# Finer loads for the last full group of adjacency rows, with the ScalarE queue relaying load completion to the TensorE loop through one counting semaphore

A Trainium2 kernel in raw Bass, reviewed for correctness before it was run.

## The reference

~~~python
import numpy as np
import jax
import jax.numpy as jnp
def _softmax(x, axis=-1):
    return jax.nn.softmax(x, axis=axis)
def _gelu(x):
    return jax.nn.gelu(x, approximate=True)
def _silu(x):
    return jax.nn.silu(x)
def _sigmoid(x):
    return jax.nn.sigmoid(x)
def _layernorm(x, axis=-1, eps=1e-05):
    m = jnp.mean(x, axis=axis, keepdims=True)
    v = jnp.var(x, axis=axis, keepdims=True)
    return (x - m) / jnp.sqrt(v + eps)
def _scatter_add(tgt, idx, src, axis=0):
    return tgt.at[idx].add(src)
def _segment_sum(src, seg, n):
    return jax.ops.segment_sum(src, seg, n)
kernel_name = 'mk_adj_resnorm_d1_adj_r2_46d33d'
def setup_inputs(seed: int=0):
    np.random.seed(seed)
    _w = jnp.asarray
    def _rec_inputs():
        import jax
        import jax.numpy as jnp
        _gk = jax.random.key(seed)
        x = -0.000929 + 1 * jax.random.normal(jax.random.fold_in(_gk, 1), (8192, 64), jnp.float32)
        _a = jax.random.bernoulli(jax.random.fold_in(_gk, 2), 0.000488281, (8192, 8192))
        _a = jnp.logical_or(_a, jnp.swapaxes(_a, -1, -2))
        _a = jnp.logical_or(_a, jnp.eye(8192, dtype=bool))
        _af = _a.astype(jnp.float32)
        _af = _af * jax.random.uniform(jax.random.fold_in(_gk, 3), (8192, 8192), jnp.float32, 0.05, 1)
        adj = _af
        return (x, adj)
    x, adj = _rec_inputs()
    def _L0_gnn_setup():
        import jax, jax.numpy as jnp
        import numpy as np
        P_DROP = 0.1
        key = jax.random.key(seed)
        k1, k2, k3 = jax.random.split(key, 3)
        N, D = (8192, 64)
        x = jax.random.normal(k1, (N, D), dtype=jnp.float32)
        adj = jax.random.uniform(k2, (N, N), dtype=jnp.float32)
        u = jax.random.uniform(k3, (N, D), dtype=jnp.float32)
        return {'x': x, 'adj': adj, 'u': u}
    _L0_gnn_all = _L0_gnn_setup()
    _L0_gnn_in = {k: v for k, v in _L0_gnn_all.items() if k in ('u',)}
    del _L0_gnn_all
    return {'x': x, 'adj': adj, 'L0_gnn_u': _L0_gnn_in['u']}
def reference(x, adj, L0_gnn_u):
    import jax
    import jax.numpy as jnp
    def _L0_gnn_ref(x, adj, u):
        import jax, jax.numpy as jnp
        import numpy as np
        P_DROP = 0.1
        keep = (u >= P_DROP).astype(x.dtype)
        x_drop = x * keep / (1.0 - P_DROP)
        return jnp.matmul(adj, x_drop)
    x = _layernorm(x + _L0_gnn_ref(x, adj, L0_gnn_u), axis=-1)
    return x
_drawn_inputs = setup_inputs
def setup_inputs(seed=0):
    import zlib
    import numpy as np
    out = dict(_drawn_inputs(seed))
    spreads = {}
    factors = {}
    for name, (base, spread) in spreads.items():
        noise = np.random.default_rng([zlib.crc32(name.encode()), seed]).standard_normal(out[name].shape)
        drawn = base * np.exp(spread * noise) if base else spread * noise
        out[name] = jnp.asarray(drawn.astype(out[name].dtype))
    for name, factor in factors.items():
        out[name] = (out[name] * factor).astype(out[name].dtype)
    return out
~~~

## The kernel before

This version passed the check below.

~~~python
import concourse.bass as bass
from concourse import mybir
from contextlib import ExitStack
N = 8192
D = 64
P = 128
KT = N // P
P_DROP = 0.1
EPS = 1e-5
R = 5
FULL = 12
TILE = R * P
SLOT_TILES = [24, 24, 16]
SLOT_FIRST = [sum(SLOT_TILES[:s]) for s in range(len(SLOT_TILES))]
SLOTS = len(SLOT_TILES)
MAIN = FULL * SLOTS
RING = KT * TILE
COLS = TILE // 2
SPLIT = TILE // COLS
TAIL = [(3, [24, 16, 10, 8, 6]), (1, [20, 18, 14, 8, 4])]
LAST = len(TAIL) - 1
FIRST_ROW = [FULL * R + sum(rows for rows, _ in TAIL[:n]) for n in range(len(TAIL))]
FIRST_PIECE = [sum(len(tiles) for _, tiles in TAIL[:n]) for n in range(len(TAIL))]
X_PARTS = 4
PART = KT * D // X_PARTS
PT = KT // X_PARTS
assert FULL * R + sum(rows for rows, _ in TAIL) == KT
assert all(sum(tiles) == KT for _, tiles in TAIL) and sum(SLOT_TILES) == KT
def pieces(n):
    rows, tiles = TAIL[n]
    at = sum(TAIL[m][0] for m in range(n)) * KT * P
    out = []
    for i, count in enumerate(tiles):
        before = sum(tiles[:i])
        out.append((before, count, at + before * rows * P, count * rows * P))
    return out
def build(nc: bass.Bass, xu: bass.AP, adj: bass.AP, out: bass.AP):
    fp32 = mybir.dt.float32
    ALU = mybir.AluOpType
    ACT = mybir.ActivationFunctionType
    out_rows = out.rearrange("(p t) d -> p (t d)", p=P)
    adj_main = adj[0:FULL * P * RING].rearrange("(g c) -> g c", g=FULL)
    def slot_block(s):
        first, width = SLOT_FIRST[s] * TILE * P, SLOT_TILES[s] * TILE * P
        return adj_main[:, first:first + width].rearrange("g (p c) -> g p c", p=P)
    def tail_block(start, width):
        first = (FULL * RING + start) * P
        return adj[first:first + width * P].rearrange("(p c) -> p c", p=P)
    with ExitStack() as ctx:
        def sb(name, shape):
            return ctx.enter_context(nc.sbuf_tensor(name, shape, fp32))
        def sem(name):
            return ctx.enter_context(nc.semaphore(name))
        def ps(name, cols):
            return ctx.enter_context(nc.psum_tensor(name, [P, cols], fp32))
        adj_ring = sb("adj_ring", [P, RING])
        x_and_u = sb("x_and_u", [P, 2 * KT * D])
        x_nat = x_and_u[:, 0:KT * D]
        x_drop = x_and_u[:, KT * D:2 * KT * D]
        normed = x_nat
        identity = sb("identity", [P, P])
        twofold = sb("twofold", [P, D])
        eps = sb("eps", [P, 1])
        acc_sb = sb("acc_sb", [P, TILE])
        summed = sb("summed", [P, R * D])
        stats = sb("stats", [P, R, 6])
        gap = sb("gap", [P, R])
        within = sb("within", [P, R])
        between = sb("between", [P, R])
        squares = sb("squares", [P, R])
        twice_mean = sb("twice_mean", [P, R])
        mean = sb("mean", [P, R])
        std = sb("std", [P, R])
        rstd = sb("rstd", [P, R])
        mean_var = sb("mean_var", [P, 2])
        acc = [ps(f"acc{b}", 512) for b in range(SPLIT)]
        tail_acc = [ps(f"tail_acc{n}", 512) for n in range(len(TAIL))]
        back = ps("back", 512)
        final = ps("final", 512)
        x_loaded = sem("x_loaded")
        chunk_loaded = [sem(f"chunk_loaded{s}") for s in range(SLOTS)]
        piece_loaded = [[sem(f"piece_loaded{n}_{i}") for i in range(len(tiles))]
                        for n, (_, tiles) in enumerate(TAIL)]
        adj_used = sem("adj_used")
        kept_ready = sem("kept_ready")
        drop_ready = sem("drop_ready")
        zeros_ready = sem("zeros_ready")
        identity_ready = sem("identity_ready")
        twofold_ready = sem("twofold_ready")
        acc_copied = sem("acc_copied")
        back_ready = sem("back_ready")
        sum_ready = sem("sum_ready")
        stats_ready = sem("stats_ready")
        gap_ready = sem("gap_ready")
        parts_ready = sem("parts_ready")
        between_ready = sem("between_ready")
        squares_ready = sem("squares_ready")
        eps_ready = sem("eps_ready")
        std_ready = sem("std_ready")
        rstd_ready = sem("rstd_ready")
        normed_ready = sem("normed_ready")
        final_ready = sem("final_ready")
        final_stats = sem("final_stats")
        final_var = sem("final_var")
        out_stored = sem("out_stored")
        block = ctx.enter_context(nc.Block())
        @block.sync
        def _(sp):
            def load(s, group):
                first, width = SLOT_FIRST[s] * TILE, SLOT_TILES[s] * TILE
                sp.dma_start(adj_ring[:, first:first + width], slot_block(s)[group]).then_inc(chunk_loaded[s], 16)
            sp.dma_start(x_and_u[:], xu).then_inc(x_loaded, 16)
            for s in range(SLOTS):
                load(s, 0)
            with sp.Fori(1, FULL) as group:
                for s in range(SLOTS):
                    sp.wait_ge(adj_used, (group - 1) * SLOTS + s + 1)
                    load(s, group)
            for n in range(len(TAIL)):
                for i, (_, _, at, width) in enumerate(pieces(n)):
                    slot = sum(at + width > first * TILE for first in SLOT_FIRST)
                    sp.wait_ge(adj_used, MAIN - SLOTS + slot)
                    sp.dma_start(adj_ring[:, at:at + width], tail_block(at, width)).then_inc(piece_loaded[n][i], 16)
            sp.wait_ge(normed_ready, FULL)
            cols = slice(0, FULL * R * D)
            sp.dma_start(out_rows[:, cols], normed[:, cols]).then_inc(out_stored, 16)
            sp.wait_ge(normed_ready, FULL + LAST)
            cols = slice(FULL * R * D, (KT - 1) * D)
            sp.dma_start(out_rows[:, cols], normed[:, cols]).then_inc(out_stored, 16)
        @block.gpsimd
        def _(pool):
            nc.gpsimd.memset(eps[:], EPS).then_inc(eps_ready, 1)
            nc.gpsimd.memset(identity[:], 0.0).then_inc(zeros_ready, 1)
            pool.wait_ge(zeros_ready, 1)
            nc.gpsimd.affine_select(out=identity[:], in_=identity[:], compare_op=ALU.not_equal, fill=1.0,
                                    base=0, pattern=[[-1, P]], channel_multiplier=1).then_inc(identity_ready, 1)
            pool.wait_ge(identity_ready, 1)
            nc.gpsimd.tensor_tensor(twofold[:], identity[:, 0:D], identity[:, D:P], ALU.add).then_inc(twofold_ready, 1)
        @block.scalar
        def _(act):
            def root(n, rows):
                act.wait_ge(squares_ready, n + 1)
                nc.scalar.activation(std[:, 0:rows], squares[:, 0:rows], ACT.Sqrt, scale=1.0 / D,
                                     bias=eps[:]).then_inc(std_ready, 1)
            act.wait_ge(eps_ready, 1)
            with act.Fori(0, FULL) as g:
                root(g, R)
            for n in range(LAST):
                root(FULL + n, TAIL[n][0])
            act.wait_ge(final_var, 1)
            nc.scalar.activation(std[:, 0:1], mean_var[:, 1:2], ACT.Sqrt, bias=eps[:]).then_inc(std_ready, 1)
            act.wait_ge(normed_ready, FULL + LAST + 1)
            cols = slice((KT - 1) * D, KT * D)
            act.dma_start(out_rows[:, cols], normed[:, cols]).then_inc(out_stored, 16)
            act.wait_ge(out_stored, 16 * 3)
        @block.tensor
        def _(pe):
            def product(into, cols, at, t):
                h = t % 2
                return nc.tensor.matmul(into[h * D:(h + 1) * D, 0:cols], x_drop[:, t * D:(t + 1) * D],
                                        adj_ring[:, at:at + cols], start=(t < 2), stop=(t >= KT - 2))
            def turn_back(rows, done):
                pe.wait_ge(acc_copied, done + 1)
                for r in range(rows):
                    last = nc.tensor.matmul(back[:, r * D:(r + 1) * D], acc_sb[:, r * P:(r + 1) * P], twofold[:],
                                            start=True, stop=True)
                last.then_inc(back_ready, 1)
            pe.wait_ge(twofold_ready, 1)
            with pe.Fori(0, FULL) as g:
                for s in range(SLOTS):
                    pe.wait_ge(chunk_loaded[s], (g + 1) * 16)
                    for pair in range(SLOT_FIRST[s], SLOT_FIRST[s] + SLOT_TILES[s], 2):
                        if pair % PT == 0:
                            pe.wait_ge(drop_ready, pair // PT + 1)
                        for b in range(SPLIT):
                            for t in (pair, pair + 1):
                                last = product(acc[b], COLS, t * TILE + b * COLS, t)
                    last.then_inc(adj_used, 1)
                turn_back(R, g)
            for n, (rows, _) in enumerate(TAIL):
                for i, (before, count, at, _) in enumerate(pieces(n)):
                    pe.wait_ge(piece_loaded[n][i], 16)
                    for t in range(before, before + count):
                        col = at + (t - before) * rows * P
                        last = product(tail_acc[n], rows * P, col, t)
                    last.then_inc(adj_used, 1)
                    if n == LAST and i == 0:
                        turn_back(TAIL[n - 1][0], FULL + n - 1)
                        nc.tensor.matmul(final[:, 0:D], identity[:], x_nat[:, (KT - 1) * D:KT * D],
                                         start=True, stop=False)
            pe.wait_ge(acc_copied, FULL + LAST + 1)
            nc.tensor.matmul(final[:, 0:D], acc_sb[:, 0:P], twofold[:], start=False, stop=True).then_inc(final_ready, 1)
        @block.vector
        def _(dve):
            def take(into, cols, used):
                dve.wait_ge(adj_used, used)
                for b, part in enumerate(into):
                    last = nc.vector.tensor_copy(acc_sb[:, b * cols:(b + 1) * cols], part[:, 0:cols])
                last.then_inc(acc_copied, 1)
            def normalise(n, row, rows):
                dve.wait_ge(back_ready, n + 1)
                nc.vector.tensor_tensor(summed[:, 0:rows * D], back[:, 0:rows * D], x_nat[:, bass.ds(row * D, rows * D)],
                                        ALU.add).then_inc(sum_ready, 1)
                dve.wait_ge(sum_ready, n + 1)
                for r in range(rows):
                    last = nc.vector.bn_stats(stats[:, r, :], summed[:, r * D:(r + 1) * D])
                last.then_inc(stats_ready, 1)
                m0, q0, m1, q1 = (stats[:, 0:rows, i] for i in (1, 2, 4, 5))
                dve.wait_ge(stats_ready, n + 1)
                nc.vector.tensor_tensor(gap[:, 0:rows], m0, m1, ALU.subtract).then_inc(gap_ready, 1)
                nc.vector.tensor_tensor(within[:, 0:rows], q0, q1, ALU.add)
                nc.vector.tensor_tensor(twice_mean[:, 0:rows], m0, m1, ALU.add).then_inc(parts_ready, 1)
                dve.wait_ge(gap_ready, n + 1)
                nc.vector.scalar_tensor_tensor(out=between[:, 0:rows], in0=gap[:, 0:rows], scalar=D / 4,
                                               in1=gap[:, 0:rows], op0=ALU.mult, op1=ALU.mult
                                               ).then_inc(between_ready, 1)
                dve.wait_ge(parts_ready, n + 1)
                nc.vector.tensor_scalar(mean[:, 0:rows], twice_mean[:, 0:rows], 0.5, None, ALU.mult)
                dve.wait_ge(between_ready, n + 1)
                nc.vector.tensor_tensor(squares[:, 0:rows], within[:, 0:rows], between[:, 0:rows],
                                        ALU.add).then_inc(squares_ready, 1)
                dve.wait_ge(std_ready, n + 1)
                nc.vector.reciprocal(rstd[:, 0:rows], std[:, 0:rows]).then_inc(rstd_ready, 1)
                dve.wait_ge(rstd_ready, n + 1)
                for r in range(rows):
                    last = nc.vector.tensor_scalar(normed[:, bass.ds((row + r) * D, D)], summed[:, r * D:(r + 1) * D],
                                                   mean[:, r:r + 1], rstd[:, r:r + 1],
                                                   ALU.subtract, ALU.mult)
                last.then_inc(normed_ready, 1)
                dve.wait_ge(normed_ready, n + 1)
            dve.wait_ge(x_loaded, 16)
            for i in range(X_PARTS):
                cols = slice(i * PART, (i + 1) * PART)
                nc.vector.scalar_tensor_tensor(out=x_drop[:, cols], in0=x_drop[:, cols], scalar=P_DROP,
                                               in1=x_nat[:, cols], op0=ALU.is_ge, op1=ALU.mult
                                               ).then_inc(kept_ready, 1)
                dve.wait_ge(kept_ready, i + 1)
                nc.vector.tensor_scalar(x_drop[:, cols], x_drop[:, cols], 1.0 / (1.0 - P_DROP), None,
                                        ALU.mult).then_inc(drop_ready, 1)
            with dve.Fori(0, FULL) as g:
                take(acc, COLS, (g + 1) * SLOTS)
                normalise(g, g * R, R)
            for n in range(LAST):
                rows = TAIL[n][0]
                take([tail_acc[n]], rows * P, MAIN + FIRST_PIECE[n] + len(TAIL[n][1]))
                normalise(FULL + n, FIRST_ROW[n], rows)
            take([tail_acc[LAST]], P, MAIN + FIRST_PIECE[LAST] + len(TAIL[LAST][1]))
            dve.wait_ge(final_ready, 1)
            nc.vector.bn_stats(stats[:, 0, :], final[:, 0:D]).then_inc(final_stats, 1)
            dve.wait_ge(final_stats, 1)
            nc.vector.bn_aggr(mean_var[:], stats[:, 0, :]).then_inc(final_var, 1)
            dve.wait_ge(std_ready, FULL + LAST + 1)
            nc.vector.reciprocal(rstd[:, 0:1], std[:, 0:1]).then_inc(rstd_ready, 1)
            dve.wait_ge(rstd_ready, FULL + LAST + 1)
            nc.vector.tensor_scalar(normed[:, (KT - 1) * D:KT * D], final[:, 0:D], mean_var[:, 0:1], rstd[:, 0:1],
                                    ALU.subtract, ALU.mult).then_inc(normed_ready, 1)
def kernel(x, adj, L0_gnn_u):
    import numpy as np
    import concourse.bacc as bacc
    from concourse.bass_utils import run_bass_kernel_spmd
    x, adj, u = np.asarray(x), np.asarray(adj), np.asarray(L0_gnn_u)
    by_row = adj.reshape(P, KT, P, KT).transpose(1, 3, 2, 0)
    blocks = np.empty(N * N, adj.dtype)
    def put(first, row, rows, before, count):
        part = by_row[row:row + rows, before:before + count].transpose(2, 1, 0, 3)
        blocks[first:first + part.size].reshape(part.shape)[...] = part
    for g in range(FULL):
        for s, (before, count) in enumerate(zip(SLOT_FIRST, SLOT_TILES)):
            put((g * RING + before * TILE) * P, g * R, R, before, count)
    for n, (rows, _) in enumerate(TAIL):
        for before, count, at, _ in pieces(n):
            put((FULL * RING + at) * P, FIRST_ROW[n], rows, before, count)
    x_and_u = np.concatenate([x.reshape(P, KT * D), u.reshape(P, KT * D)], axis=1)
    arrays = {"xu": x_and_u, "adj_blocks": blocks}
    nc = bacc.Bacc("TRN2", target_bir_lowering=False, num_devices=1)
    args = [nc.dram_tensor(name, a.shape, mybir.dt.from_np(a.dtype), kind="ExternalInput").ap()
            for name, a in arrays.items()]
    out = nc.dram_tensor("out", (N, D), mybir.dt.float32, kind="ExternalOutput").ap()
    build(nc, *args, out)
    r = run_bass_kernel_spmd(nc, [arrays], core_ids=[0])
    return r.results[0]["out"]
~~~

## The change

The last of the twelve full row groups is now loaded in four pieces of 24, 20, 12 and 8 tiles, so that its products can start and finish closer to the end of the load. The matmul loop must keep one body for all groups, so ScalarE waits on each load's own semaphore and counts `tiles_ready` up by the number of wait points that the load covers. TensorE waits on that single counter at the union of both tile splittings. The square roots on ScalarE move between these relays, and the host packs the last group to match the new pieces.

~~~diff
--- before.py
+++ after.py
@@ -12,8 +12,11 @@
 TILE = R * P
 SLOT_TILES = [24, 24, 16]
 SLOT_FIRST = [sum(SLOT_TILES[:s]) for s in range(len(SLOT_TILES))]
 SLOTS = len(SLOT_TILES)
+LAST_TILES = [24, 20, 12, 8]
+LAST_FIRST = [sum(LAST_TILES[:i]) for i in range(len(LAST_TILES))]
+WAITS = sorted(set(SLOT_FIRST + LAST_FIRST))
 MAIN = FULL * SLOTS
 RING = KT * TILE
 COLS = TILE // 2
 SPLIT = TILE // COLS
@@ -24,9 +27,9 @@
 X_PARTS = 4
 PART = KT * D // X_PARTS
 PT = KT // X_PARTS
 assert FULL * R + sum(rows for rows, _ in TAIL) == KT
-assert all(sum(tiles) == KT for _, tiles in TAIL) and sum(SLOT_TILES) == KT
+assert all(sum(tiles) == KT for _, tiles in TAIL) and sum(SLOT_TILES) == sum(LAST_TILES) == KT
 def pieces(n):
     rows, tiles = TAIL[n]
     at = sum(TAIL[m][0] for m in range(n)) * KT * P
     out = []
@@ -38,14 +41,14 @@
     fp32 = mybir.dt.float32
     ALU = mybir.AluOpType
     ACT = mybir.ActivationFunctionType
     out_rows = out.rearrange("(p t) d -> p (t d)", p=P)
-    adj_main = adj[0:FULL * P * RING].rearrange("(g c) -> g c", g=FULL)
+    adj_main = adj[0:(FULL - 1) * P * RING].rearrange("(g c) -> g c", g=FULL - 1)
     def slot_block(s):
         first, width = SLOT_FIRST[s] * TILE * P, SLOT_TILES[s] * TILE * P
         return adj_main[:, first:first + width].rearrange("g (p c) -> g p c", p=P)
-    def tail_block(start, width):
-        first = (FULL * RING + start) * P
+    def block_of(group, start, width):
+        first = (group * RING + start) * P
         return adj[first:first + width * P].rearrange("(p c) -> p c", p=P)
     with ExitStack() as ctx:
         def sb(name, shape):
             return ctx.enter_context(nc.sbuf_tensor(name, shape, fp32))
@@ -78,8 +81,10 @@
         back = ps("back", 512)
         final = ps("final", 512)
         x_loaded = sem("x_loaded")
         chunk_loaded = [sem(f"chunk_loaded{s}") for s in range(SLOTS)]
+        last_loaded = [sem(f"last_loaded{i}") for i in range(len(LAST_TILES))]
+        tiles_ready = sem("tiles_ready")
         piece_loaded = [[sem(f"piece_loaded{n}_{i}") for i in range(len(tiles))]
                         for n, (_, tiles) in enumerate(TAIL)]
         adj_used = sem("adj_used")
         kept_ready = sem("kept_ready")
@@ -111,17 +116,22 @@
                 sp.dma_start(adj_ring[:, first:first + width], slot_block(s)[group]).then_inc(chunk_loaded[s], 16)
             sp.dma_start(x_and_u[:], xu).then_inc(x_loaded, 16)
             for s in range(SLOTS):
                 load(s, 0)
-            with sp.Fori(1, FULL) as group:
+            with sp.Fori(1, FULL - 1) as group:
                 for s in range(SLOTS):
                     sp.wait_ge(adj_used, (group - 1) * SLOTS + s + 1)
                     load(s, group)
+            for i, (before, count) in enumerate(zip(LAST_FIRST, LAST_TILES)):
+                at, width = before * TILE, count * TILE
+                slot = sum(at + width > first * TILE for first in SLOT_FIRST)
+                sp.wait_ge(adj_used, MAIN - 2 * SLOTS + slot)
+                sp.dma_start(adj_ring[:, at:at + width], block_of(FULL - 1, at, width)).then_inc(last_loaded[i], 16)
             for n in range(len(TAIL)):
                 for i, (_, _, at, width) in enumerate(pieces(n)):
                     slot = sum(at + width > first * TILE for first in SLOT_FIRST)
                     sp.wait_ge(adj_used, MAIN - SLOTS + slot)
-                    sp.dma_start(adj_ring[:, at:at + width], tail_block(at, width)).then_inc(piece_loaded[n][i], 16)
+                    sp.dma_start(adj_ring[:, at:at + width], block_of(FULL, at, width)).then_inc(piece_loaded[n][i], 16)
             sp.wait_ge(normed_ready, FULL)
             cols = slice(0, FULL * R * D)
             sp.dma_start(out_rows[:, cols], normed[:, cols]).then_inc(out_stored, 16)
             sp.wait_ge(normed_ready, FULL + LAST)
@@ -141,11 +151,27 @@
             def root(n, rows):
                 act.wait_ge(squares_ready, n + 1)
                 nc.scalar.activation(std[:, 0:rows], squares[:, 0:rows], ACT.Sqrt, scale=1.0 / D,
                                      bias=eps[:]).then_inc(std_ready, 1)
+            def tell(before, count):
+                stretches = sum(before <= first < before + count for first in WAITS)
+                act.sem_inc(tiles_ready, stretches)
             act.wait_ge(eps_ready, 1)
-            with act.Fori(0, FULL) as g:
-                root(g, R)
+            for s in range(SLOTS):
+                act.wait_ge(chunk_loaded[s], 16)
+                tell(SLOT_FIRST[s], SLOT_TILES[s])
+            with act.Fori(1, FULL - 1) as g:
+                for s in range(SLOTS):
+                    act.wait_ge(chunk_loaded[s], (g + 1) * 16)
+                    tell(SLOT_FIRST[s], SLOT_TILES[s])
+                    if s == 0:
+                        root(g - 1, R)
+            for i in range(len(LAST_TILES)):
+                act.wait_ge(last_loaded[i], 16)
+                tell(LAST_FIRST[i], LAST_TILES[i])
+                if i == 0:
+                    root(FULL - 2, R)
+            root(FULL - 1, R)
             for n in range(LAST):
                 root(FULL + n, TAIL[n][0])
             act.wait_ge(final_var, 1)
             nc.scalar.activation(std[:, 0:1], mean_var[:, 1:2], ACT.Sqrt, bias=eps[:]).then_inc(std_ready, 1)
@@ -167,10 +193,11 @@
                 last.then_inc(back_ready, 1)
             pe.wait_ge(twofold_ready, 1)
             with pe.Fori(0, FULL) as g:
                 for s in range(SLOTS):
-                    pe.wait_ge(chunk_loaded[s], (g + 1) * 16)
                     for pair in range(SLOT_FIRST[s], SLOT_FIRST[s] + SLOT_TILES[s], 2):
+                        if pair in WAITS:
+                            pe.wait_ge(tiles_ready, g * len(WAITS) + WAITS.index(pair) + 1)
                         if pair % PT == 0:
                             pe.wait_ge(drop_ready, pair // PT + 1)
                         for b in range(SPLIT):
                             for t in (pair, pair + 1):
@@ -264,9 +291,11 @@
     def put(first, row, rows, before, count):
         part = by_row[row:row + rows, before:before + count].transpose(2, 1, 0, 3)
         blocks[first:first + part.size].reshape(part.shape)[...] = part
     for g in range(FULL):
-        for s, (before, count) in enumerate(zip(SLOT_FIRST, SLOT_TILES)):
+        tiles = SLOT_TILES if g < FULL - 1 else LAST_TILES
+        for i, count in enumerate(tiles):
+            before = sum(tiles[:i])
             put((g * RING + before * TILE) * P, g * R, R, before, count)
     for n, (rows, _) in enumerate(TAIL):
         for before, count, at, _ in pieces(n):
             put((FULL * RING + at) * P, FIRST_ROW[n], rows, before, count)
~~~

## The check

The check is the build for the chip, then a run in the instruction-level simulator with its race detector on. The run must end, and the outputs must be finite and agree with the reference within bounds. The ways it can end:

A. it passes
B. a data race: two accesses to the same memory (SBUF, PSUM or DRAM) that nothing orders, a PSUM bank conflict among them
C. a semaphore race: a wait that different increments can meet, or an increment or clear that is not ordered with a wait and can change what the wait sees
D. deadlock or hang: instructions wait on each other for ever, whether the build finds the cycle, the simulator stops, or the run times out
E. NaN or inf turns up in an output or on the way
F. wrong values: finite, but they differ from the reference by more than the check allows
G. a read of memory that was never written or still holds another tile's data, or an access out of bounds
H. the build refuses the kernel: no space, an operand or instruction that the hardware rules do not allow, or a check of the builder such as low-precision accumulation
I. the chip stops the program with an error

## The review, before the run

**Counts on `tiles_ready`.** `SLOT_FIRST` is [0, 24, 48] and `LAST_FIRST` is [0, 24, 44, 56], so `WAITS` is [0, 24, 44, 48, 56].
- For an ordinary group, `tell` adds 1 for tiles 0–23, 2 for 24–47 and 2 for 48–63: five in all.
- For the last group it adds 1, 1, 2 and 1, again five.
- TensorE waits for `g * len(WAITS) + WAITS.index(pair) + 1`. In the last group the base is 55, and the counter goes 56, 57, 59, 60.
- The wait at tile 44 needs 58 and is met only by the third piece, which holds tiles 44–55. The wait at 48 needs 59 and the wait at 56 needs 60.
- In ordinary groups the waits at 24 and 44 are both met by the one +2. No wait is met before its data has landed.
- All wait points are even, so `range(..., 2)` reaches each of them.
- ScalarE is the only incrementer and works in program order, so no other increment can stand in.

**Relay ordering.** `act.wait_ge(chunk_loaded[s], ...)` precedes `act.sem_inc(tiles_ready, stretches)` on the same sequencer. The increment reports a DMA that has been waited for, not an engine instruction in flight. The rule against trailing increments on the Trainium skill page "PSUM — Partial Sum Buffer" is therefore not broken. Each load wait is for the full multiple of 16. The next DMA on the same semaphore needs `adj_used`, which follows TensorE's wait, which follows ScalarE's wait. Two loads thus never share a semaphore in flight.

**Ring reuse.** The last-group loads wait for `MAIN - 2 * SLOTS + slot`, that is 31, 32, 33 and 33.
- Group 10 raises `adj_used` to 31, 32 and 33 as it leaves its slots.
- Piece 2 covers tiles 44–55 and straddles two slots; its wait of 33 covers both.
- Tail loads wait for 34 to 36, when group 11 has left its slots. TensorE still raises `adj_used` three times in that group, so the DVE counts in `take` hold.

**Deadlock.** This place deserves the least trust, because ScalarE now serves both loads and roots.
- In trip g it waits for chunk 0 of group g, tells, then runs `root(g - 1, R)`, which needs `squares_ready >= g`.
- That needs TensorE to finish group g-1 and `turn_back`. All five tells of group g-1 were given before trip g.
- It also needs DVE to be past `normalise(g-2)`, whose root ran in trip g-1.
- Chunk 0 of group g needs only group g-1's slot 0, which needs `turn_back` of g-2. The DVE work before that needs `root(g-3)`, already done.
- While ScalarE sits in the root, TensorE can run slot 0 of group g and then wait. The awaited `turn_back(g-1)` comes earlier on TensorE, so no cycle closes.
- At the end, `root(FULL - 2, R)` follows the first piece, and `root(FULL - 1, R)` follows all tells.
- Roots run 0, 1–9 from the loop's remaining trips, then 10, 11 and tail 12: each exactly once.

**Bounds and layout.** `adj_main` has eleven groups and is indexed 0 to 10. `block_of(FULL - 1, at, width)` starts at `(11 * RING + at) * P`, matching `put((g * RING + before * TILE) * P, ...)` with `LAST_TILES`. Both sides are partition-major per piece. `block_of(FULL, ...)` equals the old `tail_block`. Pieces sum to 64 tiles.

**Other buffers.** `std` and `squares` keep their handshake through `squares_ready` and `std_ready`. PSUM accumulation, `start`/`stop` flags, normalisation and output stores are untouched. SBUF use is unchanged, and five more semaphores are taken. Numerics are the same products in the same order.

**Remaining doubt.** `sem_inc` with an amount of 2 on ScalarE is new here. The builder could object, or the race detector could fail to carry order through a sequencer increment. Nothing in the code suggests either.

A 0.89, B 0.03, C 0.02, D 0.02, E 0.00, F 0.01, G 0.00, H 0.03, I 0.00.

Forecast: A

## The result

The version passed the check. It also gave the right result on a Trainium2 chip.

## An earlier try

An earlier version of this change failed with a data race:

~~~text
RaceCondition: Single-core race (core 0)
WRITE(told) without proper synchronization with prior op WRITE(told) which is Pool instruction #10, but this WRITE is only synchronized with Pool instructions through #8.
Prior Instruction I-143 :  PL Memset wait:S[chunk_loaded0]>=R[Pool_tmp_140] out=[dt.float32@told_set:[[1, 128], [1, 1]]] mode=Const constant=0  update:S[tiles_ready]++1
Current Instruction I-145 :  PL Memset out=[dt.float32@told_set:[[1, 128], [1, 1]]] mode=Const constant=0  update:S[tiles_ready]+=2
~~~

From that version to this one:

~~~diff
--- before.py
+++ after.py
@@ -63,7 +63,6 @@
         normed = x_nat
         identity = sb("identity", [P, P])
         twofold = sb("twofold", [P, D])
-        told = sb("told", [P, 1])
         eps = sb("eps", [P, 1])
         acc_sb = sb("acc_sb", [P, TILE])
         summed = sb("summed", [P, R * D])
@@ -147,25 +146,31 @@
                                     base=0, pattern=[[-1, P]], channel_multiplier=1).then_inc(identity_ready, 1)
             pool.wait_ge(identity_ready, 1)
             nc.gpsimd.tensor_tensor(twofold[:], identity[:, 0:D], identity[:, D:P], ALU.add).then_inc(twofold_ready, 1)
-            def tell(before, count):
-                stretches = sum(before <= first < before + count for first in WAITS)
-                nc.gpsimd.memset(told[:], 0.0).then_inc(tiles_ready, stretches)
-            with pool.Fori(0, FULL - 1) as g:
-                for s in range(SLOTS):
-                    pool.wait_ge(chunk_loaded[s], (g + 1) * 16)
-                    tell(SLOT_FIRST[s], SLOT_TILES[s])
-            for i in range(len(LAST_TILES)):
-                pool.wait_ge(last_loaded[i], 16)
-                tell(LAST_FIRST[i], LAST_TILES[i])
         @block.scalar
         def _(act):
             def root(n, rows):
                 act.wait_ge(squares_ready, n + 1)
                 nc.scalar.activation(std[:, 0:rows], squares[:, 0:rows], ACT.Sqrt, scale=1.0 / D,
                                      bias=eps[:]).then_inc(std_ready, 1)
+            def tell(before, count):
+                stretches = sum(before <= first < before + count for first in WAITS)
+                act.sem_inc(tiles_ready, stretches)
             act.wait_ge(eps_ready, 1)
-            with act.Fori(0, FULL) as g:
-                root(g, R)
+            for s in range(SLOTS):
+                act.wait_ge(chunk_loaded[s], 16)
+                tell(SLOT_FIRST[s], SLOT_TILES[s])
+            with act.Fori(1, FULL - 1) as g:
+                for s in range(SLOTS):
+                    act.wait_ge(chunk_loaded[s], (g + 1) * 16)
+                    tell(SLOT_FIRST[s], SLOT_TILES[s])
+                    if s == 0:
+                        root(g - 1, R)
+            for i in range(len(LAST_TILES)):
+                act.wait_ge(last_loaded[i], 16)
+                tell(LAST_FIRST[i], LAST_TILES[i])
+                if i == 0:
+                    root(FULL - 2, R)
+            root(FULL - 1, R)
             for n in range(LAST):
                 root(FULL + n, TAIL[n][0])
             act.wait_ge(final_var, 1)
~~~

## Which parts matter

Each of these was run through the same check:

- the change without its part at lines 115 to 119 (from `with sp.Fori(1, FULL) as group:`) of the kernel before: was refused by the build ("IndexError: For AP AP { tensor: Py(0x7f856566f6a0), offset: Int(0), ap: BoxedI64Pairs([[5242880, 11], [15360, 128], [1, 15360]]), const_val: None, runtime_checks: RuntimeChecks(None), dep_tracking_offset: None }, index RuntimeValue(val=RegisterHandles(handles=(RegisterHandle(name="SP_SP___fori_56_i_snap_59", engine=SP),)), min_val=1, max_val=11, guaranteed_mod_val=0, out_of_modulus=1) for dimension 0 may be out of range [0, 11): dim is bounded by [1, 11]. This range may be overly conservative - you can refine it with nc.s_assert_within/ge/le() /   line 3")

## Why

The version passed the check and gave the right result on the chip. The counts below are from the code; the slips are not run unless a run is named.

**The relay count.** TensorE runs one loop body for all twelve groups, so every group must raise `tiles_ready` by `len(WAITS)`, which is 5. An ordinary group makes three calls of `tell`, adding 1, 2 and 2. The last group makes four, adding 1, 1, 2 and 1. Its waits ask for 56, 57, 58, 59 and 60, while the counter goes 56, 57, 59, 60. The wait at tile 44 asks for 58, so it passes only with the third piece, which holds tiles 44–55. Had `tell` always added 1, the total would be 11 × 3 + 4 = 37 against a last wait of 60, and TensorE would hang.

**Order from load to product.** `act.wait_ge(chunk_loaded[s], (g + 1) * 16)` stands before the increment on the same queue. The Trainium skill page "DMA: Bandwidth & Descriptors" says that only the full 16 means that all data has landed. ScalarE alone raises `tiles_ready`, so no other increment can meet a wait.

**How the relay is carried.** In the earlier try `tell` was a Pool memset of `told` with the increment attached. The detector reported `WRITE(told) without proper synchronization with prior op WRITE(told)`: two writes of one buffer with no synchronization that orders the second after the first. The fault lay in the vehicle; the message names no wrong count. `act.sem_inc(tiles_ready, stretches)` writes no memory, so that pair of writes is gone.

**Deadlock from sharing ScalarE.** The move put the square roots and the relay on one queue. In trip g, `tell` for slot 0 comes first, then `root(g - 1, R)`, then the tells for slots 1 and 2. On TensorE, the products and `turn_back` of group g-1 precede every wait of group g. The root needs no group after g-1, and the three tells of group g-1 are all given before trip g, so no cycle closes. With `root(g, R)` at that spot, ScalarE would wait for squares of group g ahead of its tells for slots 1 and 2. TensorE would wait at tile 24 for one of those tells, ahead of the `turn_back` that leads to those squares, and both would wait for ever.

**Reuse of the ring.** The third piece covers tiles 44–55 and crosses the slot boundary at 48. Because `slot` is counted from `at + width`, it is 3 and the wait is `MAIN - 2 * SLOTS + slot` = 33, the end of group 10. Counted from `at` alone it would be 2 and the wait 32. The load could then write tiles 48–55 while group 10 still reads them.

**Loop bound and view.** `adj_main` now has `FULL - 1` = 11 groups. With the old loop `sp.Fori(1, FULL)` kept, the build refused: `for dimension 0 may be out of range [0, 11): dim is bounded by [1, 11]`. This shows that the old loop bound cannot stand with the shorter view. It says nothing of the relay.

**Packing.** The host packs group 11 by `LAST_TILES`, partition-major per piece, as `block_of(FULL - 1, at, width)` reads it. Packing it by `SLOT_TILES` would have left finite but wrong rows.

**Not settled.** No run shows whether `sem_inc` on the Pool queue would have passed, so the move to ScalarE is not shown to be needed. No time is shown, so whether finer pieces shorten the end is open.

## On a chip

A simulator pass alone leaves open how the relay behaves under real DMA timing. Here the result states that a Trainium2 run gave the right values, though how many runs were made is not shown. That the wait for 16 covers the whole load rests on the skill page on DMA; the ScalarE ordering rests on the code.

## The review in hindsight

The forecast of A was right. Two steps decided it. One wrote out the counter as 56, 57, 59, 60 and found that the wait for 58 is "met only by the third piece". The other traced ScalarE's new double duty and found that the awaited `turn_back(g-1)` comes earlier on TensorE than any wait of group g.

The review also worked out the piece that straddles two slots, with its wait of 33, and checked that `adj_main` is indexed only 0 to 10. The refused run with the old loop confirms that this bound mattered.

There is one slip of wording: "All five tells of group g-1". A group makes three calls of `tell` that add five. The argument holds either way.

The close of the deadlock trace is brief for the last group. It says where `root(FULL - 2, R)` and `root(FULL - 1, R)` stand but does not write out that the first needs no group after 10, and that the tells of group 10 are all given. The conclusion is still correct.

The remaining doubt, whether the builder takes `sem_inc` with an amount of 2 and whether a bare increment carries order in the race detector, was fair to leave open by reading; the pass answered it.

## What to carry to other kernels

When one queue relays load completions through a single counter, check that every trip raises it by exactly what the consumer's loop body expects, and match each wait to the load that meets it. If the relay needs only an increment after a semaphore wait, prefer a bare increment to a dummy write: the writes of the dummy buffer in the earlier try raced with each other. A bare increment reports the waits before it, not the completion of an engine instruction on that queue that no wait or explicit drain before it covers. When the relay shares a queue with waiting compute, list that queue's order and confirm that no blocking wait depends on an increment which that same queue gives later. When a group is peeled off, change the view and the loop bound together.
